# A change to a kernel

A Trainium2 kernel in Tile for eight cores. Each change is traced through the code before it is run; then its result is given, and at the end why.

## The inputs

From the reference program:

~~~python
kernel_name = 'mk_adaln_d1_jaxref_r8_b50e1b'
_drawn_inputs = setup_float32
def setup_float32(seed: int=0):
    np.random.seed(seed)
    _w = jnp.asarray
    def _L0_attn_setup():
        import jax, jax.numpy as jnp
        import numpy as np
        import math
        EPS_LN = 1e-05
        SCALE = 16.0
        def layer_norm(x, g):
            mean = jnp.mean(x, axis=-1, keepdims=True)
            var = jnp.var(x, axis=-1, keepdims=True)
            return (x - mean) * jax.lax.rsqrt(var + EPS_LN) * g
        def l2norm(t):
            n = jnp.linalg.norm(t, axis=-1, keepdims=True)
            return t / jnp.maximum(n, 1e-12)
        key = jax.random.key(0)
        ks = jax.random.split(key, 4)
        b, n, dim, h, dh = (4, 256, 128, 8, 64)
        inner = h * dh
        x = jax.random.normal(ks[0], (b, n, dim), dtype=jnp.float32)
        Wq = jax.random.normal(ks[1], (dim, inner), dtype=jnp.float32) * dim ** (-0.5)
        Wkv = jax.random.normal(ks[2], (dim, 2 * dh), dtype=jnp.float32) * dim ** (-0.5)
        Wout = jax.random.normal(ks[3], (inner, dim), dtype=jnp.float32) * inner ** (-0.5)
        norm_g = jnp.ones((dim,), dtype=jnp.float32)
        out_norm_g = jnp.ones((dim,), dtype=jnp.float32)
        return {'x': x, 'norm_g': norm_g, 'Wq': Wq, 'Wkv': Wkv, 'Wout': Wout, 'out_norm_g': out_norm_g}
    _L0_attn_in = _L0_attn_setup()
    def _L0_ffn_setup():
        import jax, jax.numpy as jnp
        import numpy as np
        B, T, D, E = (4, 128, 128, 8)
        HD = 4 * D
        key = jax.random.key(0)
        k1, k2, k3, k4 = jax.random.split(key, 4)
        std = 0.5 * D ** (-0.5)
        bound = 3.0 ** 0.5 * std
        x = jax.random.normal(k1, (B, T, D), dtype=jnp.float32)
        router_w = jax.random.normal(k2, (E, D), dtype=jnp.float32) * 0.02
        expert_fc = jax.random.uniform(k3, (E, D, HD), dtype=jnp.float32, minval=-bound, maxval=bound)
        expert_proj = jax.random.normal(k4, (E, D, HD), dtype=jnp.float32) * 0.02
        return {'x': x, 'router_w': router_w, 'expert_fc': expert_fc, 'expert_proj': expert_proj}
    _L0_ffn_in = _L0_ffn_setup()
    _L0_c = _w((lambda *s: np.random.randn(*s).astype(np.float32) * 0.05)(8, 128))
    _L0_wmod = _w((lambda *s: np.random.randn(*s).astype(np.float32) * 0.05)(128, 6 * 128) * 128 ** (-0.5))
    _d = {'L0_attn_x': _L0_attn_in['x'], 'L0_attn_norm_g': _L0_attn_in['norm_g'], 'L0_attn_Wq': _L0_attn_in['Wq'], 'L0_attn_Wkv': _L0_attn_in['Wkv'], 'L0_attn_Wout': _L0_attn_in['Wout'], 'L0_attn_out_norm_g': _L0_attn_in['out_norm_g'], 'L0_ffn_router_w': _L0_ffn_in['router_w'], 'L0_ffn_expert_fc': _L0_ffn_in['expert_fc'], 'L0_ffn_expert_proj': _L0_ffn_in['expert_proj'], 'L0_c': _L0_c, 'L0_wmod': _L0_wmod}
    _x0 = _d['L0_attn_x']
    _d['L0_attn_x'] = jax.random.normal(jax.random.fold_in(jax.random.key(0), 1), (8, 1024, 128), dtype=_x0.dtype)
    del _x0
    return _d
def setup_float32(seed=0):
    import zlib
    import numpy as np
    out = dict(_drawn_inputs(seed))
    spreads = {'L0_attn_norm_g': (1.0, 0.2), 'L0_attn_out_norm_g': (1.0, 0.2)}
    factors = {}
    for name, (base, spread) in spreads.items():
        noise = np.random.default_rng([zlib.crc32(name.encode()), seed]).standard_normal(out[name].shape)
        drawn = base * np.exp(spread * noise) if base else spread * noise
        out[name] = jnp.asarray(drawn.astype(out[name].dtype))
    for name, factor in factors.items():
        out[name] = (out[name] * factor).astype(out[name].dtype)
    return out
def setup_inputs():
    return {k: jnp.asarray(v).astype(jnp.bfloat16) for k, v in setup_float32(0).items()}
~~~

## The kernel

This version passes the check below. Parts that the changes do not touch are left out, as marked.

~~~python
import math
from collections import deque
from contextlib import ExitStack
import ml_dtypes
import numpy as np
from concourse import mybir
BF = mybir.dt.bfloat16
F32 = mybir.dt.float32
I16 = mybir.dt.int16
I32 = mybir.dt.int32
ACT = mybir.ActivationFunctionType
ALU = mybir.AluOpType
# ... lines 13 to 16 left out
NB = 4
CAP = 64
# ... lines 19 to 22 left out
def _consts():
    ident = np.eye(128, dtype=np.float32)
    upper = np.triu(np.ones((128, 128), np.float32))
    center = ident - 1.0 / 128.0
# ... lines 27 to 32 left out
    a = np.concatenate([ident, center, upper, sel, rev, part1, pad], axis=1)
    return a.astype(ml_dtypes.bfloat16)
class Handle:
    slot = None
# ... lines 37 to 51 stand in the diff
        self.ev[name] = Handle("dma", time)
    def place(self, task):
        op, prev = task[3], task[4]
        deps = ([prev] if prev is not None else []) if op.deps is None else op.deps
        deps = [self.ev.get(d) if isinstance(d, str) else d for d in deps]
        if None in deps:
            return None
        slot = 0.0
        if op.alloc:
            n, rel = self.pools[op.alloc]
            if len(rel) >= n:
                if rel[len(rel) - n] is None:
                    return None
# ... lines 65 to 70 stand in the diff
        return best
    def run(self):
        live = []
        while True:
            for task in self.tasks:
                task[3] = next(task[2], None)
                if task[3] is not None:
                    live.append(task)
            self.tasks = []
            if not live:
                return
            live.sort(key=lambda k: (k[0], k[1]))
# ... lines 83 to 96 stand in the diff
                rel.append(None)
            for f in op.free:
                p, i = (self.ev[f] if isinstance(f, str) else f).slot
                self.pools[p][1][i] = h.end
            if op.sig:
                self.ev[op.sig] = h
# ... lines 103 to 107 left out
def dv(n, ptr=0, mode=1):
    return 0.07 + n / (960.0 * mode) + 0.06 * ptr
def ac_(n, ap=0):
    return 0.07 + n / 1200.0 + 0.093 * ap
def pe(cols, mm=1, sw=0):
    return max(cols / 2000.0, 0.028 * mm) + 0.11 * sw
def po(n):
    return 0.1 + n * 0.002
def kernel(tc, ins, outs):
# ... lines 117 to 119 left out
    table = nc.inline_tensor(_consts(), name="ctab")
    itable = nc.inline_tensor(np.tile(np.arange(1, 513, dtype=np.int16), (128, 1)), name="itab")
    V, S, G, T = nc.vector, nc.scalar, nc.gpsimd, nc.tensor
# ... lines 123 to 133 stand in the diff
            return ps_m.tile(shape, dt, name="m", tag="m")
        ccol = const("ccol", [128, 1])
        nc.sync.dma_start(out=ccol[:], in_=c[:, :].rearrange("o d -> d o"))
# ... lines 137 to 141 left out
        cons = const("cons", [128, 396])
        nc.sync.dma_start(out=cons[:], in_=table[:, :])
        ident, center, upper = cons[:, 0:128], cons[:, 128:256], cons[:, 256:384]
        sel = cons[:, 384:386]
        rev = cons[:, 386:394]
        part1 = cons[:, 394:395]
        gcol = const("gcol", [128, 1])
        nc.sync.dma_start(out=gcol[:], in_=ins["L0_attn_norm_g"][:].rearrange("(d o) -> d o", o=1))
        w0 = const("w0", [128, 640])
        nc.gpsimd.dma_start(out=w0[:, 512:640], in_=ins["L0_attn_Wkv"][:, :])
# ... lines 152 to 158 left out
        wout = const("wout", [128, 4, 128])
# ... lines 160 to 168 left out
        for name, t in (
            ("ccol", 2.2), ("wm1", 2.5), ("x0", 2.6), ("cons", 2.9), ("gcol", 3.0), ("wkv", 3.2), ("wq", 3.6),
            ("x1", 4.0), ("wm2", 4.6), ("og", 5.0), ("wout", 5.5), ("rw", 5.8), ("wpj", 9.0), ("wfc", 13.0),
        ):
            order.at(name, t)
        es.enter_context(tc.manual_schedule(engines={ET.PE, ET.Activation, ET.DVE, ET.Pool}))
        S.preload_act_table_set("natural_log_exp_and_others")
        order.t["A"] = 1.5
# ... lines 177 to 180 left out
        ones = const("ones", [128, 128])
        G.memset(ones[:], 1.0)
        vA = const("vA", [128, 8, 65])
        G.memset(vA[:, :, 64:65], 1.0)
        def small(name, shape, dt=F32):
            return st.tile(shape, dt, name=name)
        def evac(dst, src, eng):
            if eng == "A":
# ... lines 189 to 199 stand in the diff
        dn = const("dn", [128, 8], F32)
        alph = const("alph", [128, 8], F32)
        rsall = const("rsall", [128, NB, 4, 4], F32)
        rkall = const("rkall", [128, 8])
        a2c, s2c = const("a2c", [128, 1], F32), const("s2c", [128, 1], F32)
        gag, gbf = const("gag", [128, 128]), const("gbf", [128, 128])
        woc = const("woc", [128, 4, 128])
        pjT = const("pjT", [128, 4, 8, 128])
        rT = const("rT", [128, 8])
        partf = const("partf", [128, 1], F32)
        def first_weights():
            cl = small("cl", [128, 1])
            yield Op("V", dv(1), ["ccol"])
            V.tensor_scalar(cl[:], ccol[:], -80.0, None, ALU.max)
            ce = small("ce", [128, 1])
            yield Op("A", 0.1)
            S.activation(ce[:], cl[:], ACT.Exp, scale=-1.0)
            yield Op("V", 0.35, sig="chi")
# ... lines 218 to 220 left out
            V.tensor_tensor(chi[:], cr[:], ccol[:], ALU.mult)
            V.scalar_tensor_tensor(clo[:], cr[:], ccol[:], chi[:], ALU.mult, ALU.subtract)
            h = yield Op("P", 0.15, ["chi", "wm1"], alloc="m")
            mcol = mt([128, 2])
# ... lines 225 to 227 left out
                T.matmul(mcol[:, i : i + 1], w, clo[:], start=False, stop=True)
            yield Op("V", 0.35, [h, "cons", "wm1"], free=[h], sig="silu")
            acol = small("acol", [128, 1])
# ... lines 231 to 280 stand in the diff
            tp = mt([128, 2, 128], BF)
            for i in range(2):
                T.transpose(tp[:, i, :], z[:, i, :], ident)
            yield Op("V", dv(256), free=[h], sig=f"zT{g}")
            V.tensor_copy(zT[:, f0 : f0 + 2, :], tp[:])
        def keys(g):
# ... lines 287 to 299 stand in the diff
            yield Op("V", dv(256) + dv(128) + 2 * dv(2), sig=f"dn{g}")
            V.tensor_reduce(ss[:], sq[:, :, 0:128], AX.X, ALU.add)
            V.tensor_reduce(kn[:], sq[:, :, 128:192], AX.X, ALU.add)
# ... lines 303 to 314 stand in the diff
                kr[:].unsqueeze(2).unsqueeze(3).broadcast_to([128, 2, 2, 64]),
                ALU.mult,
            )
            h = yield Op("P", pe(256, 2), [e2], alloc="m")
            tk = mt([128, 2, 128], BF)
            for i in range(2):
                T.transpose(tk[:, i, :], kh[:, i, :, :].rearrange("p a d -> p (a d)"), ident)
            if lead:
                yield Op("A", ac_(256), [h], free=[h], sig=f"kT{g}")
            else:
                yield Op("V", dv(256), [h], free=[h], sig=f"kT{g}")
            evac(kT[:, fs, :], tk[:], "A" if lead else "V")
        def vals(g, kv, kv_h):
            fs = slice(2 * g, 2 * g + 2)
            yield Op("A", 0.2, [f"dn{g}"])
            S.activation(alph[:, fs], dn[:, fs], ACT.Ln)
            S.activation(alph[:, fs], alph[:, fs], ACT.Exp, scale=-0.5)
            yield Op("V", dv(128), free=[kv_h], sig=f"vA{g}")
            V.tensor_tensor(
                vA[:, fs, 0:64], kv[:, :, 192:256], alph[:, fs].unsqueeze(2).broadcast_to([128, 2, 64]), ALU.mult
            )
        def queries(b, pairs, lead):
            np_ = len(pairs)
            p0 = pairs[0]
# ... lines 339 to 349 stand in the diff
            sq = const(f"sq{b % 2}{p0}", [128, np_, 256])
            if lead:
# ... lines 352 to 358 stand in the diff
                e = yield Op("G", po(256 * np_), [f])
                G.tensor_tensor(sq[:], q_s[:], q_s[:], ALU.mult)
            h = yield Op("P", pe(0, 2 * np_), [e], alloc="m")
            n2 = mt([128, 2, 2 * np_])
            for i in range(np_):
                for t in range(2):
                    T.matmul(n2[:, t, 2 * i : 2 * i + 2], sq[:, i, 128 * t : 128 * t + 128], sel, start=True, stop=True)
            nq = small(f"nq{b}{p0}", [128, 2, 2 * np_])
            yield Op("V", dv(4 * np_), [h, f"dn{b}"], free=[h])
            V.scalar_tensor_tensor(
                nq[:],
                dn[:, f0 : f0 + 2].unsqueeze(2).broadcast_to([128, 2, 2 * np_]),
# ... lines 371 to 387 stand in the diff
                order.ev[f"qT{b}{p}"] = order.ev[f"qT{b}{p0}"]
            V.tensor_tensor(
# ... lines 390 to 396 stand in the diff
                T.matmul(mp[:, 128 * i : 128 * i + 128], clo[:].broadcast_to([128, 128]), wmod[:, o : o + 128], start=False, stop=True)
            for i, o in enumerate((384, 512)):
                T.matmul(mp[:, 256 + i : 257 + i], wmod[:, o : o + 128], chi[:], start=True, stop=False)
                T.matmul(mp[:, 256 + i : 257 + i], wmod[:, o : o + 128], clo[:], start=False, stop=True)
            sg = const("sg", [128, 256], F32)
            mg = const("mg", [128, 256], F32)
            yield Op("V", 0.8)
            V.tensor_scalar(a2c[:], mp[:, 257:258], 1.0, None, ALU.add)
            V.tensor_copy(s2c[:], mp[:, 256:257])
            V.tensor_scalar(sg[:], mp[:, 0:256], 0.0, 2.0, ALU.is_ge, ALU.mult)
            yield Op("V", dv(256), free=[h])
            V.scalar_tensor_tensor(mg[:], sg[:], -1.0, mp[:, 0:256], ALU.add, ALU.mult)
            yield Op("V", 2 * dv(128) + dv(256))
            V.tensor_scalar(mg[:], mg[:], 0.25, None, ALU.max)
            V.scalar_tensor_tensor(gbf[:], sg[:, 128:256], -1.0, mg[:, 128:256], ALU.add, ALU.mult)
            V.scalar_tensor_tensor(mg[:, 0:128], sg[:, 0:128], -1.0, mg[:, 0:128], ALU.add, ALU.mult)
            yield Op("V", dv(128), ["og"], sig="gates")
# ... lines 414 to 429 stand in the diff
            V.tensor_copy(rT[:], rp[:])
            for cc in range(4):
                h = yield Op("P", pe(512, 4), ["wpj"], alloc="m")
                pp = mt([128, 8, 128], BF)
                for e in range(4):
                    T.transpose(pp[:, e, :], wpj0[:, e, 128 * cc : 128 * cc + 128], ident)
                yield Op("P", pe(512, 4))
                for e in range(4, 8):
                    T.transpose(pp[:, e, :], wpj0[:, e, 128 * cc : 128 * cc + 128], ident)
                for q in range(2):
                    yield Op("V", dv(512), [h, "gates"], free=[h] if q else (), sig=f"pj{cc}")
                    V.tensor_tensor(
                        pjT[:, cc, 4 * q : 4 * q + 4, :], pp[:, 4 * q : 4 * q + 4, :],
                        gbf[:].unsqueeze(1).broadcast_to([128, 4, 128]), ALU.mult,
                    )
        units = [(b, p, j) for b in range(NB) for p in range(4) for j in range(4)]
        lead_units = [(0, p, j) for j in range(4) for p in (0, 1)]
        seq = lead_units + [u for u in units if u not in lead_units]
        s_t, pts, o_t = {}, {}, {}
        ons = [const(f"on{b}", [128, 2, 512]) for b in range(NB)]
# ... lines 450 to 456 stand in the diff
                        rows = slice(64 * a, 64 * a + 64)
                        T.matmul(
                            s[:, a, 256 * jj : 256 * jj + 256], kT[rows, 2 * j + jj, :],
                            qT[rows, p, 256 * b : 256 * b + 256], start=True, stop=True,
                        )
        def exps():
            for u in seq:
                yield Op("A", 0.91, [f"s{u}"], alloc="pt", free=[f"s{u}"], sig=f"e{u}")
                pt = pts[u] = ptp.tile([128, 2, 512], BF, name="pt")
                S.activation(pt[:], s_t.pop(u)[:], ACT.Exp, scale=16.0)
        def values():
# ... lines 468 to 474 stand in the diff
                o, pt = o_t[b, p], pts.pop(u)
                for jj in range(2):
                    for a in range(2):
                        for t in range(2):
                            k = 2 * a + t
                            i0 = 256 * jj + 128 * t
                            T.matmul(
                                o[:, k, :], pt[:, a, i0 : i0 + 128], vA[:, 2 * j + jj, :],
                                start=(j == 0 and jj == 0 and k == 0), stop=(j == 3 and jj == 1),
                                skip_group_check=True,
                            )
        def normed():
            for b in range(NB):
                for p in range(4):
                    yield Op("V", 0.5, [f"pv{(b, p, 3)}"], free=[f"pv{(b, p, 0)}"], sig=f"on{b}{p}")
# ... lines 490 to 501 left out
        def pick(tail, n, aps=0, vp=0, mode=1):
            v = ("V", dv(n, vp, mode))
            return [v, ("A", ac_(n, aps))] if tail else [v]
        def out_t(b):
            tail = b == NB - 1
            pool, key = (ps_s, "s") if tail else (ps_m, "m")
            for p in range(4):
                h = yield Op("P", pe(256, 2), [f"on{b}{p}", f"post{b - 2}"] if b > 1 else [f"on{b}{p}"], alloc="m")
                tp = mt([128, 2, 128], BF)
                for t in range(2):
                    T.transpose(tp[:, t, :], ons[b][:, t, 128 * p : 128 * p + 128], ident)
                h = yield Op(pick(tail and p == 3, 256), 0, free=[h], sig=f"oT{b}{p}")
                evac(oTs[b % 2][:, p, :, :], tp[:], h.eng)
# ... lines 515 to 543 left out
                (V if h.eng == "V" else G).tensor_tensor(dst, rl[:], rl[:], ALU.mult)
# ... lines 545 to 556 left out
        def flags():
# ... lines 558 to 562 left out
            V.scalar_tensor_tensor(ok[:, 0:64], rs, 1e20, lim[:], ALU.is_le, ALU.mult)
            yield Op("V", 0.1, [f"sl{NB - 1}"])
            V.tensor_scalar(ok[:, 64:72], rkall[:], float(CAP), None, ALU.is_le)
            h = yield Op("P", 0.05, alloc="m")
            cnt = mt([128, 72])
            T.matmul(cnt[:], ones[:], ok[:], start=True, stop=True)
            bad = small("bad", [128, 72])
            yield Op("V", 0.3, free=[h], sig="flag")
            V.tensor_scalar(bad[:], cnt[:], 127.5, None, ALU.is_lt)
# ... lines 572 to 574 left out
        def send(src, b):
            with tc.collective(replica_groups=[list(range(8))], shared_outs=[every[b][:]], sems=1) as cc:
                (recv,) = cc.sems
                cc.remote_dma_broadcast_einops(every[b][:], src, remote_sem=recv, repeat="R p f -> S p R f")
                cc.wait_inc(recv, 16, acquire=[every[b][:]])
            nc.sync.dma_start(
# ... lines 581 to 586 stand in the diff
            pool, key = (ps_s, "s") if tail else (ps_m, "m")
            oT = oTs[i2]
            def wt(name, shape, dt=BF):
                return const(f"{name}{i2}", shape, dt)
            def alloc(shape, dt=F32):
                return pool.tile(shape, dt, name=key, tag=key)
            deps = [f"oT{b}3", "woc"]
            if b > 1:
                deps.append(f"post{b - 2}")
            h = yield Op("P", pe(1024, 8), deps, alloc=key)
# ... lines 597 to 601 left out
            b6 = small(f"b61{b}", [128, 2, 6])
            yield Op("V", 0.56)
            for t in range(2):
# ... lines 605 to 611 stand in the diff
            yield Op("V", 2 * dv(128, 1), deps=None if b else [h, "gates"], free=[h])
            for t in range(2):
                V.scalar_tensor_tensor(xg[:, t, :], op[:, t, :], r[:, t : t + 1], gag[:], ALU.mult, ALU.mult)
            yield Op("V", dv(256, 0, 2) + 0.56)
            V.tensor_tensor(x2[:], xg[:], x_sb[:, 2 * b : 2 * b + 2, :], ALU.add)
            mv2 = small(f"mv2{b}", [128, 2, 2])
            b62 = small(f"b62{b}", [128, 2, 6])
            for t in range(2):
# ... lines 620 to 626 stand in the diff
            for t in range(2):
                V.tensor_scalar(z2[:, t, :], x2[:, t, :], mv2[:, t, 0:1], r2[:, t : t + 1], ALU.subtract, ALU.mult)
            h = yield Op("P", pe(256, 2), alloc=key)
            hp = alloc([128, 2, 128], BF)
            for t in range(2):
                T.transpose(hp[:, t, :], z2[:, t, :], ident)
            h2T = wt("h2T", [128, 2, 128])
            h = yield Op(pick(tail, 256, 2, 2), 0, free=[h])
            if h.eng == "A":
                S.activation(h2T[:], hp[:], ACT.Identity, scale=a2c[:], bias=s2c[:])
            else:
                V.tensor_scalar(h2T[:], hp[:], a2c[:], s2c[:], ALU.mult, ALU.add)
            h = yield Op("P", 0.06, deps=None if b else [h, "rT"], alloc=key)
# ... lines 640 to 657 left out
            T.matmul(cum[:, 1, :], ones[:], oh[:, 0, :], start=False, stop=True)
# ... lines 659 to 661 left out
            yield Op("V", 0.35, free=[h], sig=f"sl{b}")
            V.tensor_scalar(eb[:], m2[:], -float(CAP), 8.0 * CAP, ALU.mult, ALU.add)
            V.tensor_tensor(mc[:], cum[:], oh[:], ALU.mult)
# ... lines 665 to 668 left out
            order.add(prio_post + 0.5, scatter_t(b, eb, csb, pmT))
            if tail:
                order.add(prio_post + 0.6, flags())
            pm = wt("pm", [128, 2, 512])
# ... lines 673 to 714 stand in the diff
                for s in range(4):
                    T.matmul(fo[:, t, :], pmT[:, s, 128 * t : 128 * t + 128], ys[:, s, :], start=(s == 0), stop=(s == 3))
            y = ys_last if tail else wt("y", [128, 256])
            yield Op("V", dv(256), [h, "flag"] if tail else None, free=[h])
            V.tensor_tensor(
                y[:, 0:256], fo[:].rearrange("k t d -> k (t d)"), x2[:].rearrange("k t d -> k (t d)"), ALU.add
# ... lines 721 to 727 stand in the diff
        order.add(-1, queries(0, (0,), True))
        order.add(-0.5, queries(0, (1,), True))
        order.add(0, exps())
# ... lines 731 to 754 stand in the diff
                for t in range(2):
                    f = 2 * b + t
                    on = const("r_on", [128, 512])
                    for hd in range(8):
                        p, rows = hd // 2, slice(64 * (hd % 2), 64 * (hd % 2) + 64)
                        s = ps_s.tile([128, 2, 512], F32, name="s")
                        for i in range(2):
                            T.matmul(
                                s[:, i, :], qT[rows, p, 128 * f : 128 * f + 128],
                                kT[rows, 4 * i : 4 * i + 4, :].rearrange("d f t -> d (f t)"), start=True, stop=True,
# ... lines 765 to 767 left out
                        V.tensor_scalar(m[:], m[:], -16.0, None, ALU.mult)
                        pr = const("r_p", [128, 8, 128])
                        S.activation(
                            pr[:].rearrange("k f t -> k (f t)"), s[:].rearrange("k a t -> k (a t)"), ACT.Exp,
                            scale=16.0, bias=m[:],
                        )
                        tp = mt([128, 8, 128], BF)
# ... lines 775 to 804 left out
                    z2 = const("r_z2", [128, 128])
# ... lines 806 to 815 left out
                    V.tensor_tensor(eq[:], eq[:], rev, ALU.mult)
# ... lines 817 to 820 left out
                    for e in range(8):
                        hh = mt([128, 4, 128])
                        for cc in range(4):
                            T.matmul(hh[:, cc, :], wfc[:, e, 128 * cc : 128 * cc + 128], h2T[:], start=True, stop=True)
                        rl = const("r_rl", [128, 4, 128])
                        V.tensor_scalar(rl[:], hh[:], 0.0, None, ALU.max)
                        V.tensor_tensor(rl[:], rl[:], rl[:], ALU.mult)
                        yp = mt([128, 128])
                        for cc in range(4):
                            T.matmul(yp[:], rl[:, cc, :], pjT[:, cc, e, :], start=(cc == 0), stop=(cc == 3))
                        V.scalar_tensor_tensor(acc[:], yp[:], oh[:, e : e + 1], acc[:], ALU.mult, ALU.add)
                    y = const(f"r_y{b}", [128, 258 if b == NB - 1 else 256])
                    V.tensor_copy(y[:, 128 * t : 128 * t + 128], acc[:])
                if b == NB - 1:
                    V.memset(y[:, 256:258], 0.0)
                send(y[:], b)
~~~

## The check

Each version is built for the chip and then run in the instruction-level simulator with its race detector on. The run must end, and the outputs must be finite and agree with the reference within bounds. A version can fail by a data race, a semaphore race, a deadlock, NaN or inf, wrong values, a read of memory that it has not written, or a refusal by the build. The simulator fills memory that was never written with NaN and refuses most reads of bytes that still belong to an earlier tile. Tile gives a tile its slot at its first write; tiles of one tag take their slots in the order in which the code first writes them, while other ready work may be reordered; a deadlock over slots is found when the kernel is built.

## Change 1, to the kernel above

~~~diff
--- before.py
+++ after.py
@@ -37,15 +37,22 @@
     def __init__(self, eng, end):
         self.eng, self.end = eng, end
 class Op:
-    def __init__(self, eng, dur, deps=None, alloc=None, free=(), sig=None):
+    def __init__(self, eng, dur, deps=None, alloc=None, free=(), sig=None, mode="full"):
+        self.mode = mode
         self.alts = eng if isinstance(eng, list) else [(eng, dur)]
         self.deps, self.alloc, self.free, self.sig = deps, alloc, free, sig
+def rank(q):
+    prio, op = q[1][0], q[1][3]
+    if q[2] == "A" and q[3] < 0.6:
+        return min(prio, -0.2)
+    return min(prio, 1.5) if op.free else prio
 class Order:
     def __init__(self, pools):
         self.t = {"P": 0.0, "A": 0.0, "V": 0.0, "G": 0.0}
         self.pools = {k: (n, []) for k, n in pools.items()}
         self.ev = {}
         self.tasks = []
+        self.mode = "full"
     def add(self, prio, gen):
         self.tasks.append([prio, len(self.tasks), gen, None, None])
     def at(self, name, time):
@@ -65,6 +72,8 @@
                 slot = rel[len(rel) - n] + HOP
         best = None
         for eng, dur in op.alts:
+            if eng == "P" and op.mode != self.mode:
+                dur += 0.11
             s = max([slot, self.t[eng]] + [d.end + (0.0 if d.eng in (eng, "dma") else HOP) for d in deps])
             if best is None or s + dur < best[0] + best[3]:
                 best = (s, task, eng, dur)
@@ -83,14 +92,16 @@
             cands = [q for q in map(self.place, live) if q]
             assert cands, [(k[0], k[3].alts, k[3].deps, k[3].alloc) for k in live]
             best = min(cands, key=lambda q: q[0])
-            for q in cands:
-                if q[2] == best[2] and q[1][0] < best[1][0] and q[0] < best[0] + 0.6 * best[3]:
+            for q in sorted(cands, key=rank):
+                if q[2] == best[2] and rank(q) < rank(best) and q[0] < best[0] + min(0.25, 0.6 * best[3]):
                     best = q
                     break
             start, task, eng, dur = best
             op = task[3]
             h = Handle(eng, start + dur)
             self.t[eng] = h.end
+            if eng == "P":
+                self.mode = op.mode
             if op.alloc:
                 rel = self.pools[op.alloc][1]
                 h.slot = (op.alloc, len(rel))
@@ -123,11 +134,11 @@
     with ExitStack() as es:
         cp = es.enter_context(tc.sbuf_pool(name="const", bufs=1))
         st = es.enter_context(tc.sbuf_pool(name="stat", bufs=1))
-        ptp = es.enter_context(tc.sbuf_pool(name="pt", bufs=8))
+        ptp = es.enter_context(tc.sbuf_pool(name="pt", bufs=16))
         ps_s = es.enter_context(tc.psum_pool(name="ps_s", bufs=2))
         ps_o = es.enter_context(tc.psum_pool(name="ps_o", bufs=1))
         ps_m = es.enter_context(tc.psum_pool(name="ps_m", bufs=3))
-        order = Order({"s": 2, "o": 1, "m": 3, "pt": 8})
+        order = Order({"s": 2, "o": 1, "m": 3, "pt": 16})
         def const(name, shape, dt=BF):
             return cp.tile(shape, dt, name=name)
         def mt(shape, dt=F32):
@@ -189,11 +200,10 @@
                 S.activation(dst, src, ACT.Copy)
             else:
                 V.tensor_copy(dst, src)
+        scol, ucol = const("scol", [128, 1]), const("ucol", [128, 1])
         chi, clo = const("chi", [128, 1]), const("clo", [128, 1])
         acw = const("acw", [128, 768])
         bq = const("bq", [128, 4], F32)
-        brow = const("brow", [128, 256])
-        G.memset(brow[:], 0.0)
         zT = const("zT", [128, 8, 128])
         kT = const("kT", [128, 8, 128])
         qT = const("qT", [128, 4, 1024])
@@ -231,50 +241,50 @@
             V.tensor_scalar(acol[:], mcol[:, 1:2], 1.0, None, ALU.add)
             aC = const("aC", [128, 128])
             V.tensor_scalar(aC[:], center, acol[:], None, ALU.mult)
-            scol = const("scol", [128, 1])
             V.tensor_copy(scol[:], mcol[:, 0:1])
             h = yield Op("P", 0.2, alloc="m")
             K = mt([128, 132])
             T.matmul(K[:, 0:128], center, aC[:], start=True, stop=True)
             T.matmul(K[:, 128:129], center, scol[:], start=True, stop=True)
-            yield Op("V", 0.5, [h, "gcol"])
+            yield Op("V", 0.45, [h, "gcol"])
             gK = const("gK", [128, 128])
             V.tensor_scalar(gK[:], K[:, 0:128], gcol[:], None, ALU.mult)
-            ucol = const("ucol", [128, 1])
             V.tensor_scalar(ucol[:], K[:, 128:129], gcol[:], None, ALU.mult)
             e = yield Op("A", ac_(128), [h], free=[h])
             S.activation(acw[:, 512:640], K[:, 0:128], ACT.Copy)
-            h = yield Op("P", 0.9, ["wkv", "wq", e], alloc="s")
+            h2 = yield Op("P", 0.12, ["wkv", e], alloc="m")
+            wk_ = mt([128, 132])
+            T.matmul(wk_[:, 0:128], gK[:], w0[:, 512:640], start=True, stop=True)
+            h = yield Op("P", 0.6, ["wq"], alloc="s")
             wp = ps_s.tile([128, 2, 512], F32, name="s")
-            T.matmul(wp[:, 1, 0:128], gK[:], w0[:, 512:640], start=True, stop=True)
-            T.matmul(wp[:, 1, 128:256], scol[:].broadcast_to([128, 128]), center, start=True, stop=True)
-            T.matmul(wp[:, 1, 256:384], ucol[:].broadcast_to([128, 128]), w0[:, 512:640], start=True, stop=True)
+            for p in range(4):
+                T.matmul(wk_[:, 128 + p : 129 + p], w0[:, 128 * p : 128 * p + 128], ucol[:], start=True, stop=True)
             T.matmul(wp[:, 0, :], gK[:], w0[:, 0:512], start=True, stop=True)
-            for p in range(4):
-                T.matmul(wp[:, 1, 384 + p : 385 + p], w0[:, 128 * p : 128 * p + 128], ucol[:], start=True, stop=True)
-            yield Op("A", ac_(128), [h], sig="acw_kv")
-            S.activation(acw[:, 640:768], wp[:, 1, 0:128], ACT.Copy)
-            e = yield Op("V", dv(256), [h], sig="brow")
-            V.tensor_copy(brow[0:1, :], wp[0:1, 1, 128:384])
-            yield Op("V", dv(4), [h], sig="bq")
-            V.tensor_copy(bq[:], wp[:, 1, 384:388])
-            yield Op("A", ac_(512), [h], free=[h], sig="acw_q")
-            S.activation(acw[:, 0:512], wp[:, 0, :], ACT.Copy)
+            yield Op("A", ac_(128), [h2], sig="acw_kv")
+            S.activation(acw[:, 640:768], wk_[:, 0:128], ACT.Copy)
+            yield Op("V", dv(4), [h], free=[h2], sig="bq")
+            V.tensor_copy(bq[:], wk_[:, 128:132])
+            yield Op("V", dv(256), [h], sig="acw_q0")
+            V.tensor_copy(acw[:, 0:256], wp[:, 0, 0:256])
+            order.add(2, late_weights(h, wp))
+        def late_weights(h, wp):
+            yield Op("A", ac_(256), ["hksq0"], free=[h], sig="acw_q1")
+            S.activation(acw[:, 256:512], wp[:, 0, 256:512], ACT.Copy)
         def tokens(g):
             f0 = 2 * g
             mv = small(f"mv0_{g}", [128, 2, 2])
             b6 = small(f"b60_{g}", [128, 2, 6])
-            yield Op("V", 0.56, ["x0" if g == 0 else "x1"])
+            yield Op("V", 0.66, ["x0"] if g == 0 else ["x1", f"z{g - 1}"])
             for i in range(2):
                 V.bn_stats(b6[:, i, :], x_sb[:, f0 + i, :])
             for i in range(2):
                 V.bn_aggr(mv[:, i, :], b6[:, i, :])
             r = small(f"r0_{g}", [128, 2])
-            yield Op("A", 0.3)
+            yield Op("A", 0.43)
             S.activation(r[:], mv[:, :, 1], ACT.Ln, bias=epst[:])
             S.activation(r[:], r[:], ACT.Exp, scale=-0.5)
             z = const(f"z{g}", [128, 2, 128])
-            yield Op("V", 2 * dv(128, 2, 4))
+            yield Op("V", 2 * dv(128, 2, 4), sig=f"z{g}")
             for i in range(2):
                 V.tensor_scalar(z[:, i, :], x_sb[:, f0 + i, :], mv[:, i, 0:1], r[:, i : i + 1], ALU.subtract, ALU.mult)
             h = yield Op("P", pe(256, 2), alloc="m")
@@ -287,13 +297,15 @@
             f0 = 2 * g
             fs = slice(f0, f0 + 2)
             lead = g == 0
-            kv_h = yield Op("P", pe(1024, 4), ["acw_kv", "brow", f"zT{g}"], alloc="m")
-            kv = mt([128, 2, 256])
+            kv_h = yield Op("P", pe(1024, 4), ["acw_kv", f"zT{g}"], alloc="s" if lead else "m")
+            kv = ps_s.tile([128, 2, 256], F32, name="s") if lead else mt([128, 2, 256])
             for i in range(2):
-                T.matmul(kv[:, i, :], zT[:, f0 + i, :], acw[:, 512:768], start=True, stop=False)
-                T.matmul(kv[:, i, :], ones[:], brow[:], start=False, stop=True)
+                T.matmul(kv[:, i, 0:128], zT[:, f0 + i, :], acw[:, 512:640], start=True, stop=False)
+                T.matmul(kv[:, i, 0:128], scol[:].broadcast_to([128, 128]), center, start=False, stop=True)
+                T.matmul(kv[:, i, 128:256], zT[:, f0 + i, :], acw[:, 640:768], start=True, stop=False)
+                T.matmul(kv[:, i, 128:256], ucol[:].broadcast_to([128, 128]), w0[:, 512:640], start=False, stop=True)
             sq = const(f"hksq{g}", [128, 2, 192])
-            yield Op("A", ac_(384))
+            yield Op("A", ac_(384), sig=f"hksq{g}")
             S.activation(sq[:], kv[:, :, 0:192], ACT.Square)
             ss = small(f"ss{g}", [128, 2])
             kn = small(f"kn{g}", [128, 2])
@@ -303,12 +315,12 @@
             V.tensor_scalar(dn[:, fs], ss[:], 1.0 / 128.0, EPS, ALU.mult, ALU.add)
             V.scalar_tensor_tensor(kn[:], dn[:, fs], 1e-24, kn[:], ALU.mult, ALU.max)
             kr = small(f"kr{g}", [128, 2])
-            e = yield Op("A", 0.3)
+            e = yield Op("A", 0.43)
             S.activation(kr[:], kn[:], ACT.Ln, scale=2.0**20)
             S.activation(kr[:], kr[:], ACT.Exp, scale=-0.5, bias=k10[:])
             kh = const(f"kh{g}", [128, 2, 2, 64])
             e2 = yield Op("V", dv(256), [e], sig=f"kh{g}")
-            order.add(0.5 if lead else 3, vals(g, kv, kv_h))
+            order.add(2.6, vals(g, kv, kv_h))
             V.tensor_tensor(
                 kh[:],
                 kv[:, :, 128:192].unsqueeze(2).broadcast_to([128, 2, 2, 64]),
@@ -339,11 +351,12 @@
             f0 = 2 * b
             cols = slice(256 * b, 256 * b + 256)
             zt = zT[:, f0 : f0 + 2, :].rearrange("p f t -> p (f t)")
-            deps = ["acw_q", f"zT{b}"]
+            deps = [f"acw_q{p0 // 2}", f"zT{b}"]
             if b:
                 deps.append("qT02" if b == 1 else f"qT{b - 1}{p0}")
-            h = yield Op("P", pe(256 * np_, np_), deps, alloc="m")
-            qp = mt([128, np_, 256])
+            po_ = p0 == 0 and lead
+            h = yield Op("P", pe(256 * np_, np_), deps, alloc="o" if po_ else "m")
+            qp = ps_o.tile([128, np_, 256], F32, name="o") if po_ else mt([128, np_, 256])
             for i, p in enumerate(pairs):
                 T.matmul(qp[:, i, :], acw[:, 128 * p : 128 * p + 128], zt, start=True, stop=True)
             q_s = const(f"q_s{b % 2}{p0}", [128, np_, 256])
@@ -352,7 +365,7 @@
                 e = yield Op("A", np_ * ac_(256, 1), [h, "bq"])
                 for i, p in enumerate(pairs):
                     S.activation(sq[:, i, :], qp[:, i, :], ACT.Square, bias=bq[:, p : p + 1])
-            f = yield Op("V", np_ * dv(256, 1), [h, "bq"], free=[h])
+            f = yield Op("V", np_ * dv(256, 1), [h, e, "bq"] if lead else [h, "bq"], free=[h])
             for i, p in enumerate(pairs):
                 V.tensor_scalar(q_s[:, i, :], qp[:, i, :], bq[:, p : p + 1], None, ALU.add)
             if not lead:
@@ -371,17 +384,29 @@
                 1e-24 / 256.0, n2[:], ALU.mult, ALU.max,
             )
             rq = small(f"rq{b}{p0}", [128, 2, 2 * np_], BF)
-            yield Op("A", 0.3)
+            yield Op("A", 0.43)
             S.activation(nq[:], nq[:], ACT.Ln, scale=2.0**20)
             S.activation(rq[:], nq[:], ACT.Exp, scale=-0.5, bias=k10[:])
-            h = yield Op("P", pe(256 * np_, 4 * np_, 2), alloc="m")
+            if not lead:
+                rqx = const(f"rqx{b % 2}{p0}", [128, 4 * np_, 64])
+                yield Op("G", po(128 * np_))
+                G.tensor_copy(
+                    rqx[:], rq[:].rearrange("k t a -> k (t a)").unsqueeze(2).broadcast_to([128, 4 * np_, 64])
+                )
+            h = yield Op("P", pe(256 * np_, 2 * np_), alloc="m", mode="col" if lead else "full")
             rb = mt([128, np_, 2, 128])
             for i in range(np_):
                 for t in range(2):
-                    for a in range(2):
+                    if lead:
+                        for a in range(2):
+                            T.matmul(
+                                rb[64 * a : 64 * a + 64, i, t, :],
+                                rq[:, t, 2 * i + a : 2 * i + a + 1].broadcast_to([128, 64]), ident, start=True, stop=True,
+                            )
+                    else:
+                        k = 2 * np_ * t + 2 * i
                         T.matmul(
-                            rb[64 * a : 64 * a + 64, i, t, :], rq[:, t, 2 * i + a : 2 * i + a + 1].broadcast_to([128, 64]), ident,
-                            start=True, stop=True,
+                            rb[:, i, t, :], rqx[:, k : k + 2, :].rearrange("k a d -> k (a d)"), ident, start=True, stop=True
                         )
             yield Op("V", dv(256 * np_), free=[h], sig=f"qT{b}{p0}")
             for p in pairs:
@@ -390,7 +415,7 @@
                 qT[:, p0 : p0 + np_, cols], q_s[:], rb[:].rearrange("k p t d -> k p (t d)"), ALU.mult
             )
         def mod_rows():
-            h = yield Op("P", pe(512, 8), ["silu", "wm2"], alloc="m")
+            h = yield Op("P", pe(512, 8), ["silu", "wm2", "qT01"], alloc="m")
             mp = mt([128, 260])
             for i, o in enumerate((256, 640)):
                 T.matmul(mp[:, 128 * i : 128 * i + 128], chi[:].broadcast_to([128, 128]), wmod[:, o : o + 128], start=True, stop=False)
@@ -414,16 +439,16 @@
             V.tensor_tensor(gag[:], mg[:, 0:128], og[:], ALU.mult)
         def prep_out():
             ws = small("ws", [128, 4])
-            yield Op("V", dv(512), ["wout"])
+            yield Op("V", dv(512), ["wout", "qT01"])
             V.tensor_reduce(ws[:], wout[:], AX.X, ALU.add)
             yield Op("V", dv(4))
             V.tensor_scalar(ws[:], ws[:], 1.0 / 128.0, None, ALU.mult)
             yield Op("G", po(512), sig="woc")
             G.tensor_tensor(woc[:], wout[:], ws[:].unsqueeze(2).broadcast_to([128, 4, 128]), ALU.subtract)
         def prep_experts():
-            yield Op("V", dv(1), ["cons"])
+            yield Op("V", dv(1), ["qT01"])
             V.tensor_copy(partf[:], part1)
-            h = yield Op("P", 0.05, ["rw"], alloc="m")
+            h = yield Op("P", 0.05, alloc="m")
             rp = mt([128, 8], BF)
             T.transpose(rp[:], rw0[:], ident[0:8, 0:8])
             yield Op("V", dv(8), free=[h], sig="rT")
@@ -450,7 +475,7 @@
         def scores():
             for u in seq:
                 b, p, j = u
-                yield Op("P", pe(512, 4, 1), [f"kT{j}", f"qT{b}{p}"], alloc="s", sig=f"s{u}")
+                yield Op("P", pe(512, 4), [f"kT{j}", f"qT{b}{p}"], alloc="s", sig=f"s{u}", mode="row")
                 s = s_t[u] = ps_s.tile([128, 2, 512], F32, name="s")
                 for jj in range(2):
                     for a in range(2):
@@ -468,7 +493,7 @@
             for u in units:
                 b, p, j = u
                 yield Op(
-                    "P", pe(520, 8, 1), [f"e{u}", f"vA{j}"], alloc="o" if j == 0 else None, free=[f"e{u}"], sig=f"pv{u}"
+                    "P", pe(520, 8), [f"e{u}", f"vA{j}"], alloc="o" if j == 0 else None, free=[f"e{u}"], sig=f"pv{u}"
                 )
                 if j == 0:
                     o_t[b, p] = ps_o.tile([128, 4, 65], F32, name="o")
@@ -581,6 +606,11 @@
                 out=out[:, :, :].rearrange("r (p f) d -> p r f d", f=8)[:, :, 2 * b : 2 * b + 2, :],
                 in_=every[b][:, :, 0:256].rearrange("p r (f d) -> p r f d", f=2),
             )
+        def evac_y(b, base, n, yp, ys, h, y0, tail):
+            h = yield Op(pick(tail, 128 * n), 0, [h], free=[y0], sig=f"ys{b}{base // 2}")
+            if n == 4:
+                order.ev[f"ys{b}1"] = h
+            evac(ys[:, base : base + n, :], yp[:], h.eng)
         def post(b):
             tail = b == NB - 1
             i2 = b % 2
@@ -605,7 +635,7 @@
                 V.bn_stats(b6[:, t, :], op[:, t, :])
             for t in range(2):
                 V.bn_aggr(mv[:, t, :], b6[:, t, :])
-            yield Op("A", 0.3)
+            yield Op("A", 0.43)
             r = ln_scale(mv, f"r1{b}")
             xg = wt("xg", [128, 2, 128])
             x2 = wt("x2", [128, 2, 128])
@@ -620,7 +650,7 @@
                 V.bn_stats(b62[:, t, :], x2[:, t, :])
             for t in range(2):
                 V.bn_aggr(mv2[:, t, :], b62[:, t, :])
-            yield Op("A", 0.3)
+            yield Op("A", 0.43)
             r2 = ln_scale(mv2, f"r2{b}")
             z2 = wt("z2", [128, 2, 128])
             yield Op("V", 2 * dv(128, 2, 4))
@@ -673,42 +703,45 @@
             yield Op("V", 2 * dv(512, 1, 4))
             for t in range(2):
                 V.tensor_scalar(pm[:, t, :], iota[:], sl[:, t : t + 1], None, ALU.is_equal)
-            h = yield Op("P", pe(1024, 2), alloc=key)
-            xp = alloc([128, 512])
-            for t in range(2):
-                T.matmul(xp[:], z2[:, t, :], pm[:, t, :], start=(t == 0), stop=(t == 1))
             xs = wt("xs", [128, 512])
-            g0 = h
-            for q in range(2):
-                qs = slice(256 * q, 256 * q + 256)
-                h = yield Op(pick(tail, 256, 2, 2), 0, [g0], free=[g0] if q else (), sig=f"xs{b}{q}")
+            parts = []
+            for qs in (slice(0, 256), slice(256, 512)) if tail else (slice(0, 512),):
+                h = yield Op("P", pe(2 * (qs.stop - qs.start), 2), alloc=key)
+                xp = alloc([128, qs.stop - qs.start])
+                for t in range(2):
+                    T.matmul(xp[:], z2[:, t, :], pm[:, t, qs], start=(t == 0), stop=(t == 1))
+                parts.append((qs, h, xp))
+            for q, (qs, h, xp) in enumerate(parts):
+                h = yield Op(pick(tail, qs.stop - qs.start, 2, 2), 0, [h], free=[h], sig=f"xs{b}{q}")
+                if not tail:
+                    order.ev[f"xs{b}1"] = h
                 if h.eng == "A":
-                    S.activation(xs[:, qs], xp[:, qs], ACT.Identity, scale=a2c[:], bias=s2c[:])
+                    S.activation(xs[:, qs], xp[:], ACT.Identity, scale=a2c[:], bias=s2c[:])
                 else:
-                    V.tensor_scalar(xs[:, qs], xp[:, qs], a2c[:], s2c[:], ALU.mult, ALU.add)
+                    V.tensor_scalar(xs[:, qs], xp[:], a2c[:], s2c[:], ALU.mult, ALU.add)
             r2s = wt("r2s", [128, 8, 4, CAP])
             for s in range(4):
                 order.add(prio_post + 0.1 * s, ffn(b, s, xs, r2s, pool, key, tail))
             ys = wt("ys", [128, 4, 128])
-            okey, opool = ("o", ps_o) if tail else (key, pool)
-            first = True
             for s in range(4):
                 deps = [f"sq{b}{s}", "pj3"] if tail else [f"sq{b}{k}" for k in range(4)] + ["pj3"]
-                h = yield Op("P", pe(512, 8, 1), deps, alloc=okey if first else None)
-                if first:
-                    y0 = h
-                    yp = opool.tile([128, 4, 128], F32, name=okey, tag=okey)
-                    first = False
+                if s % 2 == 0 and (tail or s == 0):
+                    okey, opool = ("o", ps_o) if tail and s else ("m", ps_m)
+                    h = y0 = yield Op("P", pe(512, 8), deps, alloc=okey, mode="col")
+                    yp = opool.tile([128, 2 if tail else 4, 128], F32, name=okey, tag=okey)
+                    base = s
+                else:
+                    h = yield Op("P", pe(512, 8), deps, mode="col")
                 for cc in range(4):
                     for i in range(2):
                         e = 2 * s + i
                         T.matmul(
-                            yp[CAP * i : CAP * i + CAP, s, :], r2s[:, e, cc, :], pjT[:, cc, e, :],
+                            yp[CAP * i : CAP * i + CAP, s - base, :], r2s[:, e, cc, :], pjT[:, cc, e, :],
                             start=(cc == 0), stop=(cc == 3),
                         )
-            for q in range(2):
-                h2 = yield Op(pick(tail, 256), 0, [h], free=[y0] if q else (), sig=f"ys{b}{q}")
-                evac(ys[:, 2 * q : 2 * q + 2, :], yp[:, 2 * q : 2 * q + 2, :], h2.eng)
+                if s == 3 or (tail and s == 1):
+                    n = s + 1 - base
+                    order.add(prio_post, evac_y(b, base, n, yp, ys, h, y0, tail))
             h = yield Op("P", pe(1024, 8), [f"ys{b}0", f"ys{b}1", f"pmT{b}"], alloc=key)
             fo = alloc([128, 2, 128])
             for t in range(2):
@@ -721,7 +754,7 @@
             )
             yield Op("G", 0.6, sig=f"post{b}")
             send(y[:], b)
-        prio_post = 6
+        prio_post = 0.5
         order.add(-2, first_weights())
         order.add(-1, tokens(0))
         order.add(-1, keys(0))
@@ -731,24 +764,24 @@
         order.add(1, scores())
         order.add(2, normed())
         for g in range(1, 4):
-            order.add(-0.4 + 0.1 * g, tokens(g))
-            order.add(-0.4 + 0.1 * g, keys(g))
+            order.add(2.1 + 0.1 * g, tokens(g))
+            order.add(2.1 + 0.1 * g, keys(g))
         order.add(3, queries(0, (2, 3), False))
-        order.add(4, values())
+        order.add(2.05, values())
         for b in range(1, NB):
-            order.add(5, queries(b, (0, 1), False))
-            order.add(5, queries(b, (2, 3), False))
+            order.add(0.8, queries(b, (0, 1), False))
+            order.add(0.8, queries(b, (2, 3), False))
         for b in range(NB):
-            order.add(prio_post - 1 + b * 0.01, out_t(b))
+            order.add(prio_post + b * 0.01, out_t(b))
             order.add(prio_post + b * 0.01, post(b))
-        order.add(8, mod_rows())
-        order.add(8, prep_out())
-        order.add(8, prep_experts())
+        order.add(3, mod_rows())
+        order.add(3.1, prep_out())
+        order.add(3.2, prep_experts())
         order.run()
         fl = const("fl", [1, 1], F32)
         V.tensor_reduce(fl[:], every[NB - 1][0:1, :, 256], AX.X, ALU.max)
         fi = const("fi", [1, 1], I32)
-        V.tensor_scalar(fi[:], fl[:], 0.5, None, ALU.is_gt)
+        V.tensor_scalar(fi[:], fl[:], 0.5, None, ALU.is_lt)
         flag = nc.values_load(fi[:], min_val=0, max_val=1)
         with tc.If(flag > 0):
             for b in range(NB):
~~~

### Trace

1. Hunks in order.
 - `Op`, `rank`, `Order`: a `mode` attribute, a new priority rule and a PE mode-change cost. They change emission order and, for ops with several `alts`, can change the engine chosen.
 - Pools: `pt` goes from 8 to 16 bufs, in both the pool and the model.
 - Constants: `brow` is gone; `scol` and `ucol` move up.
 - `first_weights`: new PSUM tile `wk_` (tag m); `acw` filled in four pieces, the last in the new task `late_weights`.
 - `tokens`, `keys`: extra deps; the lead `kv` moves to tag s; the bias comes from `scol`/`ucol` matmuls.
 - `queries`: first `qp` in tag o; `rqx` copied on GpSimd; full-array matmuls for `rb`.
 - Prep tasks: `qT01` deps.
 - `post`: `xp` split in the tail, `yp` in m or o, evacuation in `evac_y`.
 - Priorities, and `ALU.is_gt` becomes `ALU.is_lt` on the flag.

2. Space. A `pt` tile is 2 x 512 x 2 = 2048 bytes per partition, so eight more add 16 KiB. The largest printed constants are `pjT` at 8 KiB and `r2s` at 4 KiB for each of two names. The full total cannot be formed, because several declarations are left out. PSUM: s takes 2 x 2 banks, o 1, m 3, which is 8 of 8, as before. No new tile exceeds its tag's size: `wk_` is 528 bytes, the lead `kv` 2048 in a 4096-byte slot, and `qp` in o 1024.

3. Does the new order loop emit a first write before the old tile's last read? `place` returns None while `rel[len(rel) - n]` is None, and `rel` is filled only by the op that frees. Trips for s: `wp` is entry 0, the lead `kv` entry 1, the first score tile entry 2. Entry 2 needs entry 0, freed by `late_weights` after `hksq0`; `hksq0` needs only entry 1. Entry 3 needs entry 1, freed by `vals(0)`, which waits for `dn0`. No cycle forms.

4. Tag m: `wk_` is freed by the `bq` op. Its A reader (`acw[:, 640:768]`) is yielded earlier, so `bq` holds the last read. Non-lead `kv` tiles can hold all three m slots; each is freed by `vals`, which allocates nothing and is added before `tk` asks for m. Progress remains. Tag o: the lead `qp` is freed by V op `f`, which now depends on `e`, so the A read is emitted first.

5. Weight values. `acw_q0` covers columns 0:256, used by p = 0 and 1; `acw_q1` covers 256:512, used by p = 2 and 3. `acw_q{p0 // 2}` gives 0 for p0 = 0, 1 and 1 for p0 = 2. The pair (0, 1) starts at p0 = 0, hence `acw_q0`, and never touches the late half.

6. Bias. `scol[:].broadcast_to([128, 128])` as stationary with `center` moving gives every output row sum_d scol[d] center[d, n], the row that `brow[0:1, 0:128]` held. The `ucol` and `w0[:, 512:640]` pair gives the second half. Could the `start=True` on columns 128:256 clear the bits of 0:128? It does clear the whole bank, as the Trainium skill's PSUM page says, but the group on 0:128 has had both its matmuls by then, and PE matmuls complete in program order. Data stays.

7. `rqx`. `rq` flattened has index 2*np_*t + a. With np_ = 2: t=0, i=0 gives k=0; t=0, i=1 gives 2; t=1, i=1 gives 6, so the last slice is 6:8 of 8. As stationary against `ident`, row 64a + d of the output is `rq[token, t, 2i + a]`, the same as the two column-tile matmuls. The operand is bf16 SBUF and legal for GpSimd. The name repeats at b and b-2; `queries(b)` waits for `qT{b-1}{p0}`, which sits behind b-2's matmuls, so the single slot is free in order.

8. `xp`, tail: two s tiles of 256 columns, both written before either is read. Two slots exist, and each is freed by its own evacuation, which allocates nothing. Non-tail: one tile, and `xs{b}1` is aliased to the same handle right after the op. `ev[op.sig]` is stored before the generator resumes, as the existing `qT` alias shows.

9. `yp`. Tail: s = 0, 1 use m with base 0, s = 2, 3 use o with base 2, so index `s - base` is 0 or 1 of 2. Non-tail: base 0, s up to 3 of 4. The i halves write partitions 0:64 and 64:128, different quadrants, so interleaved groups do not clear each other. `evac_y` takes `yp`, `base` and `h` as arguments, so later rebinding is harmless. Signals: tail `ys30` and `ys31`; otherwise `ys{b}0` plus the alias. `fo` waits for both.

10. Prep tasks. Removing the `cons` and `rw` deps touches only the order model; Tile tracks the DMA writes of `cons` and `rw0`. `qT01` is signalled by the lead query task with p0 = 1, so the name exists.

11. The flag. `bad` is `cnt < 127.5`, so 1 means overflow. Unless the left-out lines 572 to 574 invert it, `every[NB - 1][0:1, :, 256]` is 0 on a good run. `is_gt 0.5` took the fallback on overflow; `is_lt` takes it when every core is fine. Does that give wrong values? The block recomputes attention from `qT` and `kT`, redoes the experts without capacity, and sends `y` again for each b. It is a complete second answer, so in the good case the output is overwritten by an equivalent one. Only real overflow would leave a wrong answer; 256 tokens over 8 experts average 32 against `CAP = 64`.

12. Do all cores branch alike? `fl` is the maximum over all eight received flags, so the branch is uniform and the collectives inside it match.

13. Fallback inputs: `qT`, `kT`, `pjT` and `wfc` are all written by the main path. `y[:, 256:258]` is memset for the last b; `r_y3` has 258 columns. Softmax subtracts the row maximum, so exp is bounded. `brow` is not read in the printed fallback lines; parts of the block are left out and cannot be checked. The second send into `every[b]` goes through `tc.collective` with `shared_outs`, the mechanism of the first; the Trainium skill does not say how it orders peers.

14. Weighing. No tile, bank or index fault follows from the printed lines. The riskiest new access is the fallback now being executed, with its second broadcast into `every[b]`; `shared_outs=[every[b][:]]` with `cc.wait_inc(recv, 16, acquire=...)` closes what is visible. The inverted test costs time and loses overflow protection, yet on these inputs it should select a correct recomputation. The forecast is a pass, with moderate doubt from the unseen fallback lines.

Verdict before the run: it passes the check (chance of passing: 69 in 100).

### Result

The version read memory that it had not written, or went out of bounds.

~~~text
concourse.bass_interp.WorkerFailure: Worker process crashed during simulation: 2 (exit code 1)
Worker 2 raised RuntimeError: Attempt to read data for sbuf tensor r_y0_3345 (id: 427) accessed memory that's potentially conflicting with
- r_y0_2938 (line 143, id: 374)
~~~

## Trying a fix

On worker 2 a read of `r_y0_3345` meets bytes still held by `r_y0_2938`; the printed call is cut. Both are `const(f"r_y{b}", ...)` at b = 0, made inside the fallback's `for t in range(2)`. At t = 0 the first tile gets columns 0:128; at t = 1 a second tile takes its slot and gets only 128:256. `send(y[:], b)` reads all 256. The loop is older than the change, whose `ALU.is_lt` set it off: `bad` is 1 for overflow, and lines 572 to 574 likely pass it on uninverted, so the block now runs on good inputs and is skipped on overflow. A repair has to restore the overflow test and give each b one tile for both halves; either alone leaves a fault.

~~~diff
--- before.py
+++ after.py
@@ -782,8 +782,9 @@
         V.tensor_reduce(fl[:], every[NB - 1][0:1, :, 256], AX.X, ALU.max)
         fi = const("fi", [1, 1], I32)
-        V.tensor_scalar(fi[:], fl[:], 0.5, None, ALU.is_lt)
+        V.tensor_scalar(fi[:], fl[:], 0.5, None, ALU.is_gt)
         flag = nc.values_load(fi[:], min_val=0, max_val=1)
         with tc.If(flag > 0):
             for b in range(NB):
+                y = const(f"r_y{b}", [128, 258 if b == NB - 1 else 256])
                 for t in range(2):
                     f = 2 * b + t
@@ -863,5 +864,4 @@
                             T.matmul(yp[:], rl[:, cc, :], pjT[:, cc, e, :], start=(cc == 0), stop=(cc == 3))
                         V.scalar_tensor_tensor(acc[:], yp[:], oh[:, e : e + 1], acc[:], ALU.mult, ALU.add)
-                    y = const(f"r_y{b}", [128, 258 if b == NB - 1 else 256])
                     V.tensor_copy(y[:, 128 * t : 128 * t + 128], acc[:])
                 if b == NB - 1:
~~~

With `is_gt` the fallback again runs only when a core reports overflow, and with one `y` per b both 128-column copies land in the tile that `send` reads. Tile names and sizes stay, so the space total does not grow. A left-out line that rebinds `y` inside the loop would be a new risk, though only in the fallback. The main path's values were never compared in the crashed run, so a hidden fault there remains possible; the printed weights and tile frees look sound. Chance of passing: 88 in 100.

The patched version passed the check.

The run confirms that the main path passes with the fallback skipped; the patched version was not run on a chip. The printed code shows that one `y` per b cures the half-written tile, but with `ALU.is_gt` this run never entered that loop, so it does not prove that hunk. The patch gives up the change's flag line. That this line skips overflow rests on left-out lines 572 to 574.

## Why change 1 failed

The deciding rule is the checker's: most reads through a later tile of bytes that still belong to an earlier one are refused, even where both tiles of a `bufs=1` name share the same slot. Before the change these lines were protected by `ALU.is_gt`, which skipped the `tc.If` block on a run without overflow.

On a chip (not run) the printed lines suggest only the checker objects to the tile: both tiles have the same shape and slot, and nothing printed overwrites columns 0:128 between the copy and the send.

The trace in hindsight. Step 13 stopped short at a true remark: "`y[:, 256:258]` is memset for the last b; `r_y3` has 258 columns." It counted columns but never asked how many tiles carry the name. The indentation of `y = const(...)`, the single half-width copy per tile and the outer `send(y[:], b)` showed the half-written tile before the run.

Step 11 rightly saw that `is_lt` runs the block when no core overflows, and the message confirms that it ran. Its claim of "a complete second answer" was assumed; the tile that `send` reads was never traced. It also named the lost protection and still took the inverted test to be harmless on these inputs. Step 14 then looked for risk at the destination `every[b]` and not at the source `y`. Its sentence "No tile, bank or index fault follows from the printed lines" was false, and the forecast of a pass rested on it.

Step 2 also slipped without effect on the result: `qT`, `[128, 4, 1024]` in bf16, is a printed constant of 8 KiB too, and it was not listed among the largest.

To carry over. When a change makes a formerly skipped branch execute, trace that branch as new code: for each tile allocated inside a loop and read whole after it, check that the last allocation alone was written in every column read.
